# A change to a kernel

A Trainium2 kernel in raw Bass. Each change is traced through the code before it is run; then its result is given, and at the end why.

## The inputs

From the reference program:

~~~python
kernel_name = 'mk_flamingo_gated_d1_seqx_r8_7cd998'
~~~

The reference program's inputs, by name, type and shape:

~~~text
x: float32 [32, 56, 128]
ctx_1024: float32 [32, 1500, 128]
g_xattn: float32 [1]
g_ffn: float32 [1]
L0_xattn_qkv_w: float32 [384, 128]
L0_xattn_qkv_b: float32 [384]
L0_xattn_sa_out_w: float32 [128, 128]
L0_xattn_sa_out_b: float32 [128]
L0_xattn_in_proj_w: float32 [384, 128]
L0_xattn_in_proj_b: float32 [384]
L0_xattn_mha_out_w: float32 [128, 128]
L0_xattn_mha_out_b: float32 [128]
L0_xattn_lin1_w: float32 [512, 128]
L0_xattn_lin1_b: float32 [512]
L0_xattn_lin2_w: float32 [128, 512]
L0_xattn_lin2_b: float32 [128]
L0_xattn_ln1_g: float32 [128]
L0_xattn_ln1_b: float32 [128]
L0_xattn_ln2_g: float32 [128]
L0_xattn_ln2_b: float32 [128]
L0_xattn_ln3_g: float32 [128]
L0_xattn_ln3_b: float32 [128]
L0_ffn_router_w: float32 [4, 128, 4]
L0_ffn_router_b: float32 [4, 4]
L0_ffn_ln_g: float32 [4, 4, 128]
L0_ffn_ln_b: float32 [4, 4, 128]
L0_ffn_w1: float32 [4, 4, 128, 512]
L0_ffn_b1: float32 [4, 4, 512]
L0_ffn_w2: float32 [4, 4, 512, 128]
L0_ffn_b2: float32 [4, 4, 128]
~~~

## The kernel

This version passes the check below. Parts that the changes do not touch are left out, as marked.

~~~python
import concourse.bass as bass
from concourse import mybir
from contextlib import ExitStack
B, NQ, NKEY, C = 32, 56, 1500, 128
HEADS, HD = 8, 16
FF = 512
LAYERS, EXPERTS = 4, 4
TOK = B * NQ
P = 128
TP = PAIR = 2 * NQ
TILES = TOK // TP
KT, KP = 12, 125
QW = HEADS * NQ
STRIPS, SR = 4, 32
GROUPS, GT = 3, 4
KW = NKEY // GROUPS
CB = 8
CW = CB * NQ
CHUNKS = TOK // CW
CT = CW // TP
FT = FF // P
MS = 64.0
SQUARES = 9
COLUMNS = 10 + FT + LAYERS * EXPERTS
ROWS = 3 * P + LAYERS * EXPERTS + 2
EPS = 1e-5
WS = 64.0
def flamingo_block(nc, x, ctx_t, squares, columns, rows, dense, moe_columns, w1, w2, b2, out):
    f32, f16 = mybir.dt.float32, mybir.dt.float16
    ALU, ACT, AX = mybir.AluOpType, mybir.ActivationFunctionType, mybir.AxisListType
    add, sub, mul = ALU.add, ALU.subtract, ALU.mult
    es = ExitStack()
    with es:
        def sb(name, shape, dt=f32):
            return es.enter_context(nc.sbuf_tensor(name, shape, dt))
        def sem(name):
            return es.enter_context(nc.semaphore(name))
        ident = sb("ident", [P, P])
        ident_ms = sb("ident_ms", [P, P], f16)
        ones32 = sb("ones32", [P, P])
        scale_h = sb("scale_h", [P, P], f16)
        ones_w = sb("ones_w", [P, P], f16)
        ones_h = ones_w[:, 0:TP]
        neghalf = sb("neghalf", [P, CT])
# ... lines 45 to 73 left out
        at = [0]
        def early(words, dt=f32):
            v = q_region[:, at[0]:at[0] + words]
            at[0] += words
            return v if dt is f32 else v.bitcast(dt)
        k32 = [early(NKEY + 4) for i in range(2)]
        k16 = [early((NKEY + 4) // 2, f16) for i in range(2)]
        v_own = [early(KT * P).rearrange("p (t c) -> p t c", t=KT) for i in range(2)]
        probs = [early(GT * QW).rearrange("p (s n) -> p s n", s=STRIPS) for i in range(2)]
        t32 = [sb(f"t32_{i}", [P, NKEY]) for i in range(2)]
        qo = sb("qo", [P, B, PAIR])
        q16 = [sb(f"q16_{i}", [P, PAIR], f16) for i in range(2)]
        q32 = [sb(f"q32_{i}", [P, PAIR]) for i in range(2)]
        part_max = sb("part_max", [P, STRIPS, GROUPS])
        neg_max = sb("neg_max", [P, STRIPS])
        max_diag = sb("max_diag", [P, STRIPS, PAIR], f16)
        shift16 = [sb(f"shift16_{i}", [P, PAIR], f16) for i in range(2)]
        o_raw = sb("o_raw", [P, 2 * PAIR])
        inverse = sb("inverse", [P, PAIR])
        w1_raw = sb("w1_raw", [P, EXPERTS, FF])
        w2_raw = sb("w2_raw", [P, EXPERTS * FT, P])
        def region(chunk, words, dt=f32, at=0):
            v = q_region[:, chunk * CB * QW + at:chunk * CB * QW + at + words]
            return v if dt is f32 else v.bitcast(dt)
        EW, HW = EXPERTS * FF // 2, FT * CW
# ... lines 99 to 122 left out
        psum = es.enter_context(nc.psum_tensor("psum", [P, 8, 512], f32))
        bank = [psum[:, i, :] for i in range(8)]
# ... lines 125 to 128 left out
        consts_made, pool_step = sem("consts_made"), sem("pool_step")
# ... lines 130 to 132 left out
        y_tr, y_tr_evac, sa_mm, sa_added, z_tr, z_tr_evac = (sem(n) for n in ("y_tr", "y_tr_evac", "sa_mm", "sa_added", "z_tr", "z_tr_evac"))
        q_mm, q_done, q16_done, q32_done = sem("q_mm"), sem("q_done"), sem("q16_done"), sem("q32_done")
        k_mm, k_done, k16_done, v_mm, v_done = (sem(n) for n in ("k_mm", "k_done", "k16_done", "v_mm", "v_done"))
        max_mm, max_read, neg_ready, diag_ready, shift_mm, shift_ready = (
            sem(n) for n in ("max_mm", "max_read", "neg_ready", "diag_ready", "shift_mm", "shift_ready"))
        score_mm, prob_done, pv_mm, o_copied = (sem(n) for n in ("score_mm", "prob_done", "pv_mm", "o_copied"))
        inv_ready, ctx_done = sem("inv_ready"), sem("ctx_done")
        x_biased = sem("x_biased")
        ca_mm, ca_added, ca_back, x2_tr, x2_tr_evac = (sem(n) for n in ("ca_mm", "ca_added", "ca_back", "x2_tr", "x2_tr_evac"))
        ff_back = sem("ff_back")
# ... lines 143 to 153 left out
        LN_IN, LN_ONE, LN_TWO, LN_THREE, LN_OUTER = range(5)
        LN_SLOT = (0, 1, 0, 1, 2)
        BR = 32
        def chunk(c):
            return slice(CT * c, CT * (c + 1)) if is_int(c) else bass.ds(c * CT, CT)
        def tiles_of(bank_i):
            return bank[bank_i][0:TP, :].rearrange("p (t c) -> p t c", t=CT)
        def units_before(l, g, e):
            return g * EXPERTS + (CHUNKS * EXPERTS * l + e)
        def expert_groups(engine, body):
            for l in range(LAYERS):
                peeled = 2 if l == LAYERS - 1 else 1
                for g in range(peeled):
                    body(l, g)
                with engine.Fori(peeled, CHUNKS) as g:
                    body(l, g)
        def chained(engine, s, base):
            done = [0]
            def link(ins):
                done[0] += 1
                ins.then_inc(s, 1)
                engine.wait_ge(s, base + done[0])
            return link
        def router_terms(m):
            slot = m % 2 if is_int(m) and m < CHUNKS else 0
            return e_stds[0:TP, slot, :], lg_biases[0:TP, slot, :, :]
        def follower(l, g):
            if is_int(g, 0):
                return CHUNKS * l + CHUNKS - 1, l, CHUNKS - 1
            if l == LAYERS - 1:
                return None
            return g + (CHUNKS * (l + 1) - 1), l + 1, g - 1
        block = es.enter_context(nc.Block())
        def seq_pairs(engine, step):
            step(0, 0)
            step(1, 1)
            with engine.Fori(1, B // 2 - 1) as i:
                for par in range(2):
                    step(i * 2 + par, par)
            step(B - 2, 0)
            step(B - 1, 1)
        def is_int(b, v=None):
            return type(b) is int and (v is None or b == v)
        def one(v, b):
            return v[:, b, :] if is_int(b) else v[:, bass.ds(b, 1), :].rearrange("p o w -> p (o w)")
        K_BANKS, V_BANKS, SHIFT_BANK = (6, 7, 6), (6, 7, 5), 5
        M_BANKS = (5, 6, 7, 5, 6, 7, 5, 6, 5, 6, 7, 5)
        MAXES = STRIPS * GROUPS
        @block.sync
        def _(sp):
            x_v = x.rearrange("(t p) c -> p t c", p=TP)
            for c in range(CHUNKS):
                sp.dma_start(x_tm[0:TP, chunk(c), :], x_v[:, chunk(c), :]).then_inc(x_loaded[c], 16)
            for b in range(2):
                sp.dma_start(t32[b][:], ctx_t[b]).then_inc(t_loaded[b], 16)
            sp.dma_start(dense_s[:], dense).then_inc(w_loaded, 16)
            sp.dma_start(moe_columns_s[:], moe_columns).then_inc(moe_loaded, 16)
            sp.dma_start(w1_raw[:], w1[0]).then_inc(w1_loaded, 16)
            sp.dma_start(w2_raw[:], w2[0]).then_inc(w2_loaded, 16)
            for l in range(LAYERS):
                sp.wait_ge(b2_cleared, l + 1)
                for row in (0, BR):
                    sp.dma_start(b2_raw[l][row:row + 1, :], b2[l:l + 1, :]).then_inc(b2_loaded, 16)
            def load_t(b, par):
                if not is_int(b) or b >= 2:
                    sp.wait_ge(v_mm, (b - 1) * GROUPS)
                sp.dma_start(t32[par][:], ctx_t[b] if is_int(b) else ctx_t[bass.ds(b, 1), :, :].rearrange("o p n -> (o p) n")).then_inc(t_loaded[par], 16)
            with sp.Fori(1, B // 2) as i:
                for par in range(2):
                    load_t(i * 2 + par, par)
            for l in range(1, LAYERS):
                sp.wait_ge(w_split, 2 * EXPERTS * l - EXPERTS)
                sp.dma_start(w1_raw[:], w1[l]).then_inc(w1_loaded, 16)
                sp.wait_ge(w_split, 2 * EXPERTS * l)
                sp.dma_start(w2_raw[:], w2[l]).then_inc(w2_loaded, 16)
            out_v = out.rearrange("(t p) c -> p t c", p=TP)
            for g in range(CHUNKS):
                sp.wait_ge(out_ready, g + 1)
                sp.dma_start(out_v[:, chunk(g), :], x_tm[0:TP, chunk(g), :]).then_inc(out_stored, 16)
            sp.wait_ge(out_stored, 16 * CHUNKS)
        @block.gpsimd
        def _(pool):
            steps = [0]
            def step(ins):
                steps[0] += 1
                ins.then_inc(pool_step, 1)
                pool.wait_ge(pool_step, steps[0])
            step(nc.gpsimd.memset(ident[:], 0.0))
            step(nc.gpsimd.affine_select(out=ident[:], in_=ident[:], compare_op=ALU.not_equal, fill=1.0, base=0,
                                         pattern=[[-1, P]], channel_multiplier=1))
            nc.gpsimd.tensor_scalar(ident_ms[:], ident[:], 1.0 / MS, None, mul).then_inc(consts_made, 1)
            nc.gpsimd.memset(ones32[:], 1.0).then_inc(consts_made, 1)
            nc.gpsimd.memset(scale_h[:], MS / SR).then_inc(consts_made, 1)
            nc.gpsimd.memset(ones_w[:], 1.0).then_inc(consts_made, 1)
            for l in range(LAYERS):
                nc.gpsimd.memset(b2_raw[l][:, :], 0.0).then_inc(b2_cleared, 1)
            step(nc.gpsimd.memset(lower[:], 0.0))
            for e in range(1, EXPERTS):
                nc.gpsimd.memset(lower[:, e, 0:e], 1.0)
            nc.gpsimd.memset(gap[:], 0.0).then_inc(y_saved, 1)
            step(nc.gpsimd.memset(neghalf[:], -0.5))
            T = nc.gpsimd.tensor_tensor
            def scale(k, c):
                at = LN_SLOT[k], slice(CT * c, CT * (c + 1))
                pool.wait_ge(var_ready[k], c + 1)
                step(T(ln_scale[0:TP, *at], ln_var[0:TP, *at], neghalf[0:TP, :], ALU.pow))
                T(ln_shift[0:TP, *at], ln_neg[0:TP, *at], ln_scale[0:TP, *at], mul).then_inc(scale_ready[k], 1)
            for c in range(CHUNKS):
                scale(LN_IN, c)
# ... lines 263 to 278 left out
            def split_share(l, g):
                for k in (2 * g, 2 * g + 1):
                    split_piece(l, k)
# ... lines 282 to 291 left out
            def to_halves(b, par):
                for r in range(GROUPS):
                    pool.wait_ge(k_done, b * GROUPS + (r + 1))
                    keys = slice(r * KW, (r + 1) * KW)
                    T(k16[par][:, keys], k32[par][:, keys], ones32[:, 0:1].to_broadcast([P, KW]), mul).then_inc(k16_done, 1)
                    if r == 0:
                        pool.wait_ge(q_done, b // CB + 1 if is_int(b) else CHUNKS)
                        nc.gpsimd.tensor_copy(q16[par][:, :], one(qo, b)[:, 0:PAIR]).then_inc(q16_done, 1)
                nc.gpsimd.tensor_copy(q32[par][:, :], one(qo, b)[:, 0:PAIR]).then_inc(q32_done, 1)
            def sequence(b, par):
                if not (is_int(b) and b >= B - 2):
                    to_halves(b + 2, par)
                if is_int(b):
                    if b == 0:
                        split_ready(0)
                    for k in range(2):
                        split_piece(0, 2 * (b if b < 2 else b - (B - 4)) + k)
# ... lines 309 to 311 left out
            TS = nc.gpsimd.tensor_scalar
            E_LINKS = 6
# ... lines 314 to 367 left out
        def _(act):
            for dst, src in fold_loads:
                act.dma_start(dst, src).then_inc(fold_loaded, 16)
            def normalise(k, c, src, dst):
                act.wait_ge(scale_ready[k], c + 1)
                for i in range(CT):
                    t = CT * c + i
                    last = nc.scalar.activation(dst[0:TP, t, :], src(t, i), ACT.Identity, bias=ln_shift[0:TP, LN_SLOT[k], t:t + 1],
                                                scale=ln_scale[0:TP, LN_SLOT[k], t:t + 1])
                last.then_inc(normed[k], 1)
            def gained(c, bank_i, gain, s):
                a = {} if gain is None else {"scale": gain[:, 0:1], "bias": gain[:, 1:2]}
                nc.scalar.activation(f_t[:, c * CW:(c + 1) * CW], bank[bank_i][:, 0:CW], ACT.Identity, **a).then_inc(s, 1)
            def key_copy(b, par):
                for r in range(GROUPS):
                    act.wait_ge(k_mm, b * GROUPS + (r + 1))
                    nc.scalar.copy(k32[par][:, r * KW:(r + 1) * KW], bank[K_BANKS[r]][:, 0:KW]).then_inc(k_done, 1)
            def value_copy(b, par):
                for g in range(GROUPS):
                    act.wait_ge(v_mm, b * GROUPS + (g + 1))
                    nc.scalar.copy(v_own[par][0:KP, GT * g:GT * (g + 1), :],
                                   bank[V_BANKS[g]][0:KP, :].rearrange("p (t c) -> p t c", t=GT)).then_inc(v_done, 1)
            for c in range(CHUNKS):
                normalise(LN_IN, c, lambda t, i: x_tm[0:TP, t, :], y_tm)
            act.wait_ge(fold_loaded, 16 * len(fold_loads))
            nc.scalar.activation(gates, gates, ACT.Tanh).then_inc(gates_done, 1)
            act.wait_ge(w_loaded, 16)
            for s in range(CHUNKS + 2):
# ... lines 396 to 404 left out
                if 1 <= s <= CHUNKS:
                    act.wait_ge(z_tr, s)
                    gained(s - 1, 2, ln1_s, z_tr_evac)
            def probabilities(b, g, ring):
                act.wait_ge(score_mm, b * GROUPS + (g + 1))
                if not (is_int(b, 0) and g < 2):
                    act.wait_ge(pv_mm, b * GROUPS + (g - 1))
                nc.scalar.activation(probs[ring][0:KP, :, :], psum[0:KP, 0:STRIPS, 0:QW], ACT.Exp).then_inc(prob_done, 1)
            def copy_sums(b):
                act.wait_ge(pv_mm, b * GROUPS + GROUPS)
                if not is_int(b, 0):
                    act.wait_ge(ctx_done, b)
                nc.scalar.copy(o_raw[:, :], bank[4][:, 0:2 * PAIR]).then_inc(o_copied, 1)
            def sequence(b, par):
                probabilities(b, 0, par)
                if not is_int(b, 0):
                    copy_sums(b - 1)
                if not is_int(b, B - 1):
                    value_copy(b + 1, 1 - par)
                probabilities(b, 1, 1 - par)
                probabilities(b, 2, par)
                if not (is_int(b) and b >= B - 2):
                    key_copy(b + 2, par)
            seq_pairs(act, sequence)
            copy_sums(B - 1)
            def split_xt(m, g):
                act.wait_ge(xt_mm, m + 1)
                nc.scalar.copy(xt_hi[:, bass.ds(g * CW, CW)], bank[6][:, 0:CW]).then_inc(xthi_done, 1)
            def gate(m):
                act.wait_ge(gap_ready, m + 1)
                nc.scalar.activation(gap[0:TP], gap[0:TP], ACT.Tanh, scale=0.5).then_inc(gate_tanh, 1)
            def bank_tiles(i_bank):
                return lambda t, i: bank[i_bank][0:TP, i * P:(i + 1) * P]
# ... lines 438 to 495 left out
        def _(dve):
            steps = [0]
            def step(ins):
                steps[0] += 1
                ins.then_inc(vec_step, 1)
                dve.wait_ge(vec_step, steps[0])
            V = nc.vector
# ... lines 503 to 525 left out
            def queries(c):
                dve.wait_ge(q_mm, c + 1)
                for half in range(2):
                    last = V.tensor_scalar(qo[:, c * CB:(c + 1) * CB, half * NQ:(half + 1) * NQ],
                                           bank[3 + half][:, 0:CW].rearrange("p (b n) -> p b n", b=CB),
                                           bq_s[half], HD ** -0.5, add, mul)
                last.then_inc(q_done, 1)
            def maximum(b, k):
                dve.wait_ge(max_mm, b * MAXES + (k + 1))
                r, st = divmod(k, STRIPS)
                V.tensor_reduce(out=part_max[0:PAIR, st, r:r + 1], in_=bank[M_BANKS[k]][0:PAIR, 0:KW],
                                axis=AX.X, op=ALU.max).then_inc(max_read, 1)
            def shift(b, par):
                dve.wait_ge(max_read, b * MAXES + MAXES)
                V.tensor_reduce(out=neg_max[0:PAIR, :], in_=part_max[0:PAIR, :, :], axis=AX.X, op=ALU.max, negate=True).then_inc(neg_ready, 1)
                dve.wait_ge(neg_ready, b + 1)
                wide = [PAIR, STRIPS, PAIR]
                V.tensor_tensor(max_diag[0:PAIR, :, :], ident_ms[0:PAIR, None, 0:PAIR].to_broadcast(wide),
                                neg_max[0:PAIR, :, None].to_broadcast(wide), mul).then_inc(diag_ready, 1)
                dve.wait_ge(shift_mm, b + 1)
                V.tensor_copy(shift16[par][:, :], bank[SHIFT_BANK][:, 0:PAIR]).then_inc(shift_ready, 1)
            def fold_b1(l, bank_i):
                dve.wait_ge(b1_mm, l + 1)
                V.tensor_tensor(b1_fold[l % 2][:], bank[bank_i][:, 256:256 + EXPERTS * FT], b1_s[:, l, :], add).then_inc(b1_done, 1)
            dve.wait_ge(consts_made, 4)
            for s in range(CHUNKS + 2):
                if s < CHUNKS:
                    dve.wait_ge(normed[LN_IN], s + 1)
# ... lines 554 to 565 left out
                    V.tensor_scalar(g3_row, g3_row, gates[:, 0:1], None, mul)
                    V.tensor_scalar(b3_row, b3_row, gates[:, 0:1], None, mul).then_inc(rows_gated, 1)
            def divide(b):
                dve.wait_ge(o_copied, b + 1)
                V.reciprocal(inverse[:, :], o_raw[:, PAIR:2 * PAIR]).then_inc(inv_ready, 1)
                dve.wait_ge(inv_ready, b + 1)
                V.tensor_tensor(one(qo, b)[:, 0:PAIR], o_raw[:, 0:PAIR], inverse[:, :], mul).then_inc(ctx_done, 1)
            for k in range(MAXES):
                maximum(0, k)
            shift(0, 0)
            fold_b1(0, 0)
            def sequence(b, par):
                more = not is_int(b, B - 1)
                if more:
                    for k in range(8):
                        maximum(b + 1, k)
                if not is_int(b, 0):
                    divide(b - 1)
                if more:
                    for k in range(8, MAXES):
                        maximum(b + 1, k)
                    shift(b + 1, 1 - par)
            seq_pairs(dve, sequence)
            divide(B - 1)
            def to_residual(c, bank_i, bias, s):
                V.scalar_tensor_tensor(out=f_t[:, c * CW:(c + 1) * CW], in0=bank[bank_i][:, 0:CW], scalar=bias[:, 0:1],
                                       in1=f_t[:, c * CW:(c + 1) * CW], op0=add, op1=add).then_inc(s, 1)
            def bank_tiles(i_bank):
                return lambda t, i: bank[i_bank][0:TP, i * P:(i + 1) * P]
            def outer_residual(c):
                dve.wait_ge(normed[LN_THREE], c + 1)
                z, xc = z_tm[0:TP, chunk(c), :], x_tm[0:TP, chunk(c), :]
                step(V.tensor_tensor(z, z, g3_row[0:TP, None, :].to_broadcast([TP, CT, P]), mul))
                if c == 0:
                    dve.wait_ge(x_biased, 1)
                step(V.tensor_tensor(xc, xc, z, add))
                variances(LN_OUTER, c, lambda t, i: x_tm[0:TP, t, :])
            def e_statistics(m, src):
                if not is_int(m, 0):
                    dve.wait_ge(e_normed, m)
                for i in range(CT):
                    last = V.bn_stats(e_stats_s[0:TP, i, :], src(i))
                last.then_inc(e_stats, 1)
            def split_xt(m, g):
                dve.wait_ge(xthi_done, m + 1)
                V.tensor_tensor(xt_lo[:, bass.ds(g * CW, CW)], bank[6][:, 0:CW], xt_hi[:, bass.ds(g * CW, CW)], sub).then_inc(xtlo_done, 1)
            RANK_LINKS, WEIGH_LINKS = 9, 2
# ... lines 613 to 635 left out
            def weigh_experts(m, g):
                link = chained(dve, route_step, m * (RANK_LINKS + WEIGH_LINKS) + RANK_LINKS)
                dve.wait_ge(gate_tanh, m + 1)
                link(V.tensor_tensor(best[a], best[a], gap[a, :, None].to_broadcast(te), mul))
                link(V.tensor_tensor(best[a], best[a], picked[a], add))
                d = comb_s[a, g, :, :] if is_int(g) else comb_s[a, bass.ds(g, 1), :, :].rearrange("p o t e -> p (o t) e")
                V.tensor_scalar(d, best[a], 0.5 / WS, None, mul).then_inc(comb_ready, 1)
            def output_bias(l):
                if l == 0:
                    dve.wait_ge(b2_loaded, 16 * 2 * LAYERS)
                rows = slice(0, P)
                step(V.tensor_scalar(b2_raw[l][rows, :], b2_raw[l][rows, :], WS, None, mul))
                step(V.tensor_copy(b2_parts[l][rows, :], b2_raw[l][rows, :]))
                V.tensor_tensor(b2_parts[l][BR:BR + 1, :], b2_raw[l][BR:BR + 1, :], b2_parts[l][BR:BR + 1, :], sub).then_inc(b2_ready, 1)
            def dense_residual(c):
                dve.wait_ge(ff2_mm, c + 1)
                to_residual(c, 2, l2b_s, ff2_added)
                dve.wait_ge(ff_back, c + 1)
                variances(LN_THREE, c, bank_tiles(5))
# ... lines 655 to 678 left out
            def low_parts(l, g, e):
                u, par = units_before(l, g, e), e % 2
                dve.wait_ge(hhi_done, u + 1)
                V.tensor_tensor(h_lo[par], h32[par], h_hi[par], sub).then_inc(hlo_done, 1)
# ... lines 683 to 701 left out
            def finish(g):
                V.scalar_tensor_tensor(out=x_tm[0:TP, chunk(g), :], in0=y_grp[0:TP],
                                       scalar=gates[0:TP, 1:2], in1=x_tm[0:TP, chunk(g), :], op0=mul, op1=add).then_inc(out_ready, 1)
# ... lines 705 to 744 left out
        def _(pe):
            def mm(dst, lhs, rhs, start=True, stop=True):
                return nc.tensor.matmul(dst, lhs, rhs, start=start, stop=stop)
            pe.wait_ge(fold_loaded, 16 * len(fold_loads))
            pe.wait_ge(consts_made, 4)
            mm(bank[3][:, 0:128], sa_wv_s, sa_wot_s)
            mm(bank[3][:, 128:256], sa_bv_s[:, 0:1].to_broadcast([P, P]), sa_wot_s)
            mm(bank[3][:, 256:257], wot_s, bv_s[:])
            last = mm(bank[3][:, 260:276], ones32[:], rw_s)
            last.then_inc(folds_mm, 1)
            def to_features(c, src, bank_i, s):
                for i in range(CT):
                    last = nc.tensor.transpose(bank[bank_i][:, i * TP:(i + 1) * TP], src[0:TP, CT * c + i, :], ident[0:TP, 0:TP])
                last.then_inc(s, 1)
            def to_tokens(c, bank_i, s):
                for i in range(CT):
                    t = CT * c + i
                    last = nc.tensor.transpose(bank[bank_i][0:TP, i * P:(i + 1) * P], f_t[:, t * TP:(t + 1) * TP], ident[:])
                last.then_inc(s, 1)
            def queries(c):
                if c == 0:
                    pe.wait_ge(folds_done, 2)
                else:
                    pe.wait_ge(q_done, c)
                for half in range(2):
                    last = mm(bank[3 + half][:, 0:CW], wq_s[half], f_t[:, c * CW:(c + 1) * CW])
                last.then_inc(q_mm, 1)
            def key_rows(b, par, r):
                if r == 0:
                    pe.wait_ge(t_loaded[par], 16 * (b // 2 + 1) if is_int(b) else (b - par) * 8 + 16)
                mm(bank[K_BANKS[r]][:, 0:KW], wk_s, t32[par][:, r * KW:(r + 1) * KW]).then_inc(k_mm, 1)
            def value_tiles(b, par, g):
                for i in range(GT):
                    t = GT * g + i
                    last = mm(bank[V_BANKS[g]][0:KP, i * P:(i + 1) * P], t32[par][:, t * KP:(t + 1) * KP], wv_s)
                last.then_inc(v_mm, 1)
            def maximum(b, par, k):
                r, st = divmod(k, STRIPS)
                rows = slice(st * SR, (st + 1) * SR)
                if k == 0:
                    pe.wait_ge(q16_done, b + 1)
                if st == 0:
                    pe.wait_ge(k16_done, b * GROUPS + (r + 1))
                mm(bank[M_BANKS[k]][0:PAIR, 0:KW], q16[par][rows, :], k16[par][rows, r * KW:(r + 1) * KW]).then_inc(max_mm, 1)
            def spread_shift(b):
                pe.wait_ge(diag_ready, b + 1)
                for st in range(STRIPS):
                    last = mm(bank[SHIFT_BANK][st * SR:(st + 1) * SR, 0:PAIR], ones_w[0:PAIR, 0:SR], max_diag[0:PAIR, st, :])
                last.then_inc(shift_mm, 1)
            def scores(b, par, g):
                if g == 0:
                    pe.wait_ge(q32_done, b + 1)
                    pe.wait_ge(shift_ready, b + 1)
                if not (is_int(b, 0) and g == 0):
                    pe.wait_ge(prob_done, b * GROUPS + g)
                for st in range(STRIPS):
                    rows = slice(st * SR, (st + 1) * SR)
                    nc.tensor.matmul(bank[st][0:KP, 0:QW].rearrange("p (t n) -> p t n", t=GT), scale_h[rows, 0:KP],
                                     shift16[par][rows, None, :].to_broadcast([SR, GT, PAIR]), start=True, stop=False)
                for i in range(GT):
                    t = GT * g + i
                    for st in range(STRIPS):
                        rows = slice(st * SR, (st + 1) * SR)
                        last = mm(bank[st][0:KP, i * PAIR:(i + 1) * PAIR], k32[par][rows, t * KP:(t + 1) * KP],
                                  q32[par][rows, :], False, i == GT - 1)
                last.then_inc(score_mm, 1)
            def weighted(b, par, g, ring):
                pe.wait_ge(prob_done, b * GROUPS + (g + 1))
                if g == 0:
                    pe.wait_ge(v_done, b * GROUPS + GROUPS)
                    if not is_int(b, 0):
                        pe.wait_ge(o_copied, b)
                for i in range(GT):
                    t = GT * g + i
                    for st in range(STRIPS):
                        out_rows, p = slice(st * SR, (st + 1) * SR), probs[ring][0:KP, st, i * PAIR:(i + 1) * PAIR]
                        nc.tensor.matmul(bank[4][out_rows, 0:PAIR], v_own[par][0:KP, t, out_rows], p,
                                         start=t == 0, stop=t == KT - 1, skip_group_check=True)
                    for st in range(STRIPS):
                        out_rows, p = slice(st * SR, (st + 1) * SR), probs[ring][0:KP, st, i * PAIR:(i + 1) * PAIR]
                        last = nc.tensor.matmul(bank[4][out_rows, PAIR:2 * PAIR], ones32[0:KP, 0:SR], p,
                                                start=False, stop=t == KT - 1, skip_group_check=True)
                last.then_inc(pv_mm, 1)
            def fold_b1(l, bank_i, k0=0, k1=EXPERTS * FT):
                if k0 == 0:
                    pe.wait_ge(w1_loaded, 16 * (l + 1))
                    if l == 0:
                        pe.wait_ge(moe_loaded, 16)
                for k in range(k0, k1):
                    e, q = divmod(k, FT)
                    last = mm(bank[bank_i][:, 256 + k:257 + k], w1_raw[:, e, q * P:(q + 1) * P],
                              moe_b_s[:, EXPERTS * l + e:EXPERTS * l + e + 1])
                if k1 == EXPERTS * FT:
                    last.then_inc(b1_mm, 1)
            for s in range(CHUNKS + 2):
# ... lines 840 to 848 left out
                    queries(s - 2)
                if 1 <= s <= 2:
                    for r in range(GROUPS):
                        if s == 2 or r == 2:
                            pe.wait_ge(k_done, GROUPS + 1 if s == 2 and r == 2 else (GROUPS, GROUPS - 1, 1)[r])
                        key_rows(s - 1, s - 1, r)
                if s == 3:
                    for g in range(GROUPS):
                        if g == 0:
                            pe.wait_ge(k_done, 2 * GROUPS)
                        value_tiles(0, 0, g)
                if s < CHUNKS:
                    pe.wait_ge(y_tr_evac, s + 1)
                    if s:
# ... lines 863 to 869 left out
                    if s > 1:
                        pe.wait_ge(z_tr_evac, s - 1)
                    to_features(s - 1, z_tm, 2, z_tr)
            M_BEFORE = (None, None, None, 0, 1, 2, 3, 4, 6, 7, 5, 8)
            pe.wait_ge(v_done, GROUPS)
            for k in range(MAXES):
                if k >= 3:
                    pe.wait_ge(max_read, M_BEFORE[k] + 1)
                maximum(0, 0, k)
            fold_b1(0, 0)
            pe.wait_ge(max_read, MAXES)
            spread_shift(0)
            pe.wait_ge(b1_done, 1)
            pe.wait_ge(q_done, CHUNKS)
            def sequence(b, par):
                more, keys = not is_int(b, B - 1), not (is_int(b) and b >= B - 2)
                read = lambda k: pe.wait_ge(max_read, (b + 1) * MAXES + (k + 1))
                scores(b, par, 0)
                if more:
                    pe.wait_ge(shift_ready, b + 1)
                    maximum(b + 1, 1 - par, 0)
                    pe.wait_ge(k_done, b * GROUPS + 2 * GROUPS)
                    maximum(b + 1, 1 - par, 1)
                    maximum(b + 1, 1 - par, 2)
                    read(0)
                    maximum(b + 1, 1 - par, 3)
                if not is_int(b, 0):
                    weighted(b - 1, 1 - par, 2, 1 - par)
                if more:
                    for g in range(GROUPS):
                        read(g + 1)
                        value_tiles(b + 1, 1 - par, g)
                scores(b, par, 1)
                if more:
                    for k in range(4, 8):
                        if k < 7:
                            pe.wait_ge(v_done, b * GROUPS + (GROUPS + k - 3))
                        else:
                            read(4)
                        maximum(b + 1, 1 - par, k)
                weighted(b, par, 0, par)
                scores(b, par, 2)
                if more:
                    for k in range(8, MAXES):
                        if k < 10:
                            read(k - 2)
                        elif k == 10:
                            read(5)
                        else:
                            read(8)
                        maximum(b + 1, 1 - par, k)
                weighted(b, par, 1, 1 - par)
                if keys:
                    for r in range(2):
                        read(9 + r)
                        key_rows(b + 2, par, r)
                if more:
                    read(11)
                    spread_shift(b + 1)
                if keys:
                    pe.wait_ge(k_done, b * GROUPS + (2 * GROUPS + 1))
                    key_rows(b + 2, par, 2)
            seq_pairs(pe, sequence)
            weighted(B - 1, 1, 2, 1)
            def project(c, k0, k1):
                if k0 == 0:
                    pe.wait_ge(ctx_done, (c + 1) * CB)
                    if c:
                        pe.wait_ge(ca_added, c)
                for k in range(k0, k1):
                    last = mm(bank[0][:, 0:CW], wo_s[k], qo[:, c * CB:(c + 1) * CB, k * NQ:(k + 1) * NQ], k == 0, k == 1)
                if k1 == 2:
                    last.then_inc(ca_mm, 1)
            project(0, 0, 2)
            def transposes_e(m, g):
                pe.wait_ge(e_normed, m + 1)
                if not is_int(m, 0):
                    pe.wait_ge(xtlo_done, m)
                for i in range(CT):
                    last = nc.tensor.transpose(bank[6][:, i * TP:(i + 1) * TP], z_grp[0:TP, i, :], ident[0:TP, 0:TP])
                last.then_inc(xt_mm, 1)
# ... lines 951 to 1060 left out
_OUT = (B, NQ, C)
def kernel(**inputs):
# ... lines 1063 to 1069 left out
    ctx, out_w = a["ctx_1024"], a["L0_xattn_mha_out_w"]
    def own_heads(w, half):
        keep = _np.arange(C) // HD % 2 == half
        return _np.where(keep, w, _np.zeros_like(w))
    layout = {
        "x": a["x"].reshape(TOK, C),
        "ctx_t": ctx.transpose(0, 2, 1),
        "squares": _np.stack([qkv_w[2 * C:3 * C], a["L0_xattn_sa_out_w"].T, out_w.T,
                              own_heads(in_w[0:C].T, 0), own_heads(in_w[0:C].T, 1), in_w[C:2 * C].T, in_w[2 * C:3 * C].T]
                             + [own_heads(out_w, half).T for half in range(2)], 1),
        "columns": _np.concatenate([_np.stack([
            qkv_b[2 * C:3 * C], in_b[2 * C:3 * C], a["L0_xattn_mha_out_b"], a["L0_xattn_lin2_b"],
            a["L0_xattn_ln1_g"], a["L0_xattn_ln1_b"], a["L0_xattn_ln2_g"], a["L0_xattn_ln2_b"],
# ... lines 1083 to 1097 left out
    for name, v in layout.items():
        v = _np.ascontiguousarray(v)
        arrays[f"in_{name}"] = v
        args.append(nc.dram_tensor(f"in_{name}", v.shape, _mybir.dt.from_np(v.dtype), kind="ExternalInput").ap())
    args.append(nc.dram_tensor("out", (TOK, C), _mybir.dt.float32, kind="ExternalOutput").ap())
# ... lines 1103 to 1106 left out
~~~

## The check

Each version is built for the chip and then run in the instruction-level simulator with its race detector on. The run must end, and the outputs must be finite and agree with the reference within bounds. A version can fail by a data race, a semaphore race, a deadlock, NaN or inf, wrong values, a read of memory that it has not written, or a refusal by the build. The simulator fills memory that was never written with NaN and refuses most reads of bytes that still belong to an earlier tile.

## Change 1, to the kernel above

~~~diff
--- before.py
+++ after.py
@@ -36,8 +36,8 @@
         def sem(name):
             return es.enter_context(nc.semaphore(name))
         ident = sb("ident", [P, P])
-        ident_ms = sb("ident_ms", [P, P], f16)
         ones32 = sb("ones32", [P, P])
+        swap = sb("swap", [P, P])
         scale_h = sb("scale_h", [P, P], f16)
         ones_w = sb("ones_w", [P, P], f16)
         ones_h = ones_w[:, 0:TP]
@@ -78,7 +78,7 @@
             return v if dt is f32 else v.bitcast(dt)
         k32 = [early(NKEY + 4) for i in range(2)]
         k16 = [early((NKEY + 4) // 2, f16) for i in range(2)]
-        v_own = [early(KT * P).rearrange("p (t c) -> p t c", t=KT) for i in range(2)]
+        v_own = [early(KT * 2 * P).rearrange("p (t h w) -> p t h w", t=KT, h=HEADS) for i in range(2)]
         probs = [early(GT * QW).rearrange("p (s n) -> p s n", s=STRIPS) for i in range(2)]
         t32 = [sb(f"t32_{i}", [P, NKEY]) for i in range(2)]
         qo = sb("qo", [P, B, PAIR])
@@ -86,9 +86,8 @@
         q32 = [sb(f"q32_{i}", [P, PAIR]) for i in range(2)]
         part_max = sb("part_max", [P, STRIPS, GROUPS])
         neg_max = sb("neg_max", [P, STRIPS])
-        max_diag = sb("max_diag", [P, STRIPS, PAIR], f16)
         shift16 = [sb(f"shift16_{i}", [P, PAIR], f16) for i in range(2)]
-        o_raw = sb("o_raw", [P, 2 * PAIR])
+        o_raw = sb("o_raw", [P, PAIR])
         inverse = sb("inverse", [P, PAIR])
         w1_raw = sb("w1_raw", [P, EXPERTS, FF])
         w2_raw = sb("w2_raw", [P, EXPERTS * FT, P])
@@ -133,10 +132,10 @@
         y_tr, y_tr_evac, sa_mm, sa_added, z_tr, z_tr_evac = (sem(n) for n in ("y_tr", "y_tr_evac", "sa_mm", "sa_added", "z_tr", "z_tr_evac"))
         q_mm, q_done, q16_done, q32_done = sem("q_mm"), sem("q_done"), sem("q16_done"), sem("q32_done")
         k_mm, k_done, k16_done, v_mm, v_done = (sem(n) for n in ("k_mm", "k_done", "k16_done", "v_mm", "v_done"))
-        max_mm, max_read, neg_ready, diag_ready, shift_mm, shift_ready = (
-            sem(n) for n in ("max_mm", "max_read", "neg_ready", "diag_ready", "shift_mm", "shift_ready"))
+        max_mm, max_read, neg_ready, shift_mm, shift_ready = (
+            sem(n) for n in ("max_mm", "max_read", "neg_ready", "shift_mm", "shift_ready"))
         score_mm, prob_done, pv_mm, o_copied = (sem(n) for n in ("score_mm", "prob_done", "pv_mm", "o_copied"))
-        inv_ready, ctx_done = sem("inv_ready"), sem("ctx_done")
+        own_mm, inv_ready, ctx_done = sem("own_mm"), sem("inv_ready"), sem("ctx_done")
         x_biased = sem("x_biased")
         ca_mm, ca_added, ca_back, x2_tr, x2_tr_evac = (sem(n) for n in ("ca_mm", "ca_added", "ca_back", "x2_tr", "x2_tr_evac"))
         ff_back = sem("ff_back")
@@ -196,8 +195,8 @@
             return type(b) is int and (v is None or b == v)
         def one(v, b):
             return v[:, b, :] if is_int(b) else v[:, bass.ds(b, 1), :].rearrange("p o w -> p (o w)")
-        K_BANKS, V_BANKS, SHIFT_BANK = (6, 7, 6), (6, 7, 5), 5
-        M_BANKS = (5, 6, 7, 5, 6, 7, 5, 6, 5, 6, 7, 5)
+        K_BANKS, V_BANKS, SHIFT_BANK = (7, 7, 6), (7, 7, 7), 5
+        M_BANKS = (5, 6) * 6
         MAXES = STRIPS * GROUPS
         @block.sync
         def _(sp):
@@ -241,10 +240,13 @@
             step(nc.gpsimd.memset(ident[:], 0.0))
             step(nc.gpsimd.affine_select(out=ident[:], in_=ident[:], compare_op=ALU.not_equal, fill=1.0, base=0,
                                          pattern=[[-1, P]], channel_multiplier=1))
-            nc.gpsimd.tensor_scalar(ident_ms[:], ident[:], 1.0 / MS, None, mul).then_inc(consts_made, 1)
             nc.gpsimd.memset(ones32[:], 1.0).then_inc(consts_made, 1)
             nc.gpsimd.memset(scale_h[:], MS / SR).then_inc(consts_made, 1)
             nc.gpsimd.memset(ones_w[:], 1.0).then_inc(consts_made, 1)
+            upper = ident[:, :].rearrange("p (s a x) -> p s a x", s=STRIPS, a=2)[:, :, 1:2, :].to_broadcast([P, STRIPS, 2, HD])
+            nc.gpsimd.tensor_copy(swap[:, :].rearrange("p (s a x) -> p s a x", s=STRIPS, a=2), upper).then_inc(consts_made, 1)
+            for i in range(2):
+                nc.gpsimd.memset(v_own[i][0:KP, :, :, HD:SR], 1.0).then_inc(consts_made, 1)
             for l in range(LAYERS):
                 nc.gpsimd.memset(b2_raw[l][:, :], 0.0).then_inc(b2_cleared, 1)
             step(nc.gpsimd.memset(lower[:], 0.0))
@@ -385,8 +387,8 @@
             def value_copy(b, par):
                 for g in range(GROUPS):
                     act.wait_ge(v_mm, b * GROUPS + (g + 1))
-                    nc.scalar.copy(v_own[par][0:KP, GT * g:GT * (g + 1), :],
-                                   bank[V_BANKS[g]][0:KP, :].rearrange("p (t c) -> p t c", t=GT)).then_inc(v_done, 1)
+                    nc.scalar.copy(v_own[par][0:KP, GT * g:GT * (g + 1), :, 0:HD],
+                                   bank[V_BANKS[g]][0:KP, :].rearrange("p (t h w) -> p t h w", t=GT, h=HEADS)).then_inc(v_done, 1)
             for c in range(CHUNKS):
                 normalise(LN_IN, c, lambda t, i: x_tm[0:TP, t, :], y_tm)
             act.wait_ge(fold_loaded, 16 * len(fold_loads))
@@ -414,7 +416,7 @@
                 act.wait_ge(pv_mm, b * GROUPS + GROUPS)
                 if not is_int(b, 0):
                     act.wait_ge(ctx_done, b)
-                nc.scalar.copy(o_raw[:, :], bank[4][:, 0:2 * PAIR]).then_inc(o_copied, 1)
+                nc.scalar.copy(o_raw[:, :], bank[4][:, 0:PAIR]).then_inc(o_copied, 1)
             def sequence(b, par):
                 probabilities(b, 0, par)
                 if not is_int(b, 0):
@@ -538,16 +540,12 @@
             def shift(b, par):
                 dve.wait_ge(max_read, b * MAXES + MAXES)
                 V.tensor_reduce(out=neg_max[0:PAIR, :], in_=part_max[0:PAIR, :, :], axis=AX.X, op=ALU.max, negate=True).then_inc(neg_ready, 1)
-                dve.wait_ge(neg_ready, b + 1)
-                wide = [PAIR, STRIPS, PAIR]
-                V.tensor_tensor(max_diag[0:PAIR, :, :], ident_ms[0:PAIR, None, 0:PAIR].to_broadcast(wide),
-                                neg_max[0:PAIR, :, None].to_broadcast(wide), mul).then_inc(diag_ready, 1)
                 dve.wait_ge(shift_mm, b + 1)
-                V.tensor_copy(shift16[par][:, :], bank[SHIFT_BANK][:, 0:PAIR]).then_inc(shift_ready, 1)
+                V.tensor_scalar(shift16[par][:, :], bank[SHIFT_BANK][:, 0:PAIR], 1.0 / MS, None, mul).then_inc(shift_ready, 1)
             def fold_b1(l, bank_i):
                 dve.wait_ge(b1_mm, l + 1)
                 V.tensor_tensor(b1_fold[l % 2][:], bank[bank_i][:, 256:256 + EXPERTS * FT], b1_s[:, l, :], add).then_inc(b1_done, 1)
-            dve.wait_ge(consts_made, 4)
+            dve.wait_ge(consts_made, 6)
             for s in range(CHUNKS + 2):
                 if s < CHUNKS:
                     dve.wait_ge(normed[LN_IN], s + 1)
@@ -566,9 +564,10 @@
                     V.tensor_scalar(g3_row, g3_row, gates[:, 0:1], None, mul)
                     V.tensor_scalar(b3_row, b3_row, gates[:, 0:1], None, mul).then_inc(rows_gated, 1)
             def divide(b):
+                dve.wait_ge(own_mm, b + 1)
+                V.reciprocal(inverse[:, :], bank[SHIFT_BANK][:, P:P + PAIR]).then_inc(inv_ready, 1)
+                dve.wait_ge(inv_ready, b + 1)
                 dve.wait_ge(o_copied, b + 1)
-                V.reciprocal(inverse[:, :], o_raw[:, PAIR:2 * PAIR]).then_inc(inv_ready, 1)
-                dve.wait_ge(inv_ready, b + 1)
                 V.tensor_tensor(one(qo, b)[:, 0:PAIR], o_raw[:, 0:PAIR], inverse[:, :], mul).then_inc(ctx_done, 1)
             for k in range(MAXES):
                 maximum(0, k)
@@ -577,14 +576,11 @@
             def sequence(b, par):
                 more = not is_int(b, B - 1)
                 if more:
-                    for k in range(8):
+                    for k in range(MAXES):
                         maximum(b + 1, k)
+                    shift(b + 1, 1 - par)
                 if not is_int(b, 0):
                     divide(b - 1)
-                if more:
-                    for k in range(8, MAXES):
-                        maximum(b + 1, k)
-                    shift(b + 1, 1 - par)
             seq_pairs(dve, sequence)
             divide(B - 1)
             def to_residual(c, bank_i, bias, s):
@@ -746,7 +742,7 @@
             def mm(dst, lhs, rhs, start=True, stop=True):
                 return nc.tensor.matmul(dst, lhs, rhs, start=start, stop=stop)
             pe.wait_ge(fold_loaded, 16 * len(fold_loads))
-            pe.wait_ge(consts_made, 4)
+            pe.wait_ge(consts_made, 6)
             mm(bank[3][:, 0:128], sa_wv_s, sa_wot_s)
             mm(bank[3][:, 128:256], sa_bv_s[:, 0:1].to_broadcast([P, P]), sa_wot_s)
             mm(bank[3][:, 256:257], wot_s, bv_s[:])
@@ -773,11 +769,12 @@
                 if r == 0:
                     pe.wait_ge(t_loaded[par], 16 * (b // 2 + 1) if is_int(b) else (b - par) * 8 + 16)
                 mm(bank[K_BANKS[r]][:, 0:KW], wk_s, t32[par][:, r * KW:(r + 1) * KW]).then_inc(k_mm, 1)
-            def value_tiles(b, par, g):
-                for i in range(GT):
+            def value_tiles(b, par, g, i0=0, i1=GT):
+                for i in range(i0, i1):
                     t = GT * g + i
                     last = mm(bank[V_BANKS[g]][0:KP, i * P:(i + 1) * P], t32[par][:, t * KP:(t + 1) * KP], wv_s)
-                last.then_inc(v_mm, 1)
+                if i1 == GT:
+                    last.then_inc(v_mm, 1)
             def maximum(b, par, k):
                 r, st = divmod(k, STRIPS)
                 rows = slice(st * SR, (st + 1) * SR)
@@ -787,9 +784,10 @@
                     pe.wait_ge(k16_done, b * GROUPS + (r + 1))
                 mm(bank[M_BANKS[k]][0:PAIR, 0:KW], q16[par][rows, :], k16[par][rows, r * KW:(r + 1) * KW]).then_inc(max_mm, 1)
             def spread_shift(b):
-                pe.wait_ge(diag_ready, b + 1)
+                pe.wait_ge(neg_ready, b + 1)
                 for st in range(STRIPS):
-                    last = mm(bank[SHIFT_BANK][st * SR:(st + 1) * SR, 0:PAIR], ones_w[0:PAIR, 0:SR], max_diag[0:PAIR, st, :])
+                    last = mm(bank[SHIFT_BANK][st * SR:(st + 1) * SR, 0:PAIR], neg_max[0:PAIR, st:st + 1].to_broadcast([PAIR, SR]),
+                              ident[0:PAIR, 0:PAIR])
                 last.then_inc(shift_mm, 1)
             def scores(b, par, g):
                 if g == 0:
@@ -808,23 +806,25 @@
                         last = mm(bank[st][0:KP, i * PAIR:(i + 1) * PAIR], k32[par][rows, t * KP:(t + 1) * KP],
                                   q32[par][rows, :], False, i == GT - 1)
                 last.then_inc(score_mm, 1)
-            def weighted(b, par, g, ring):
-                pe.wait_ge(prob_done, b * GROUPS + (g + 1))
-                if g == 0:
-                    pe.wait_ge(v_done, b * GROUPS + GROUPS)
-                    if not is_int(b, 0):
-                        pe.wait_ge(o_copied, b)
-                for i in range(GT):
+            def weighted(b, par, g, ring, i0=0, i1=GT):
+                if i0 == 0:
+                    pe.wait_ge(prob_done, b * GROUPS + (g + 1))
+                    if g == 0:
+                        pe.wait_ge(v_done, b * GROUPS + GROUPS)
+                        if not is_int(b, 0):
+                            pe.wait_ge(o_copied, b)
+                for i in range(i0, i1):
                     t = GT * g + i
-                    for st in range(STRIPS):
-                        out_rows, p = slice(st * SR, (st + 1) * SR), probs[ring][0:KP, st, i * PAIR:(i + 1) * PAIR]
-                        nc.tensor.matmul(bank[4][out_rows, 0:PAIR], v_own[par][0:KP, t, out_rows], p,
-                                         start=t == 0, stop=t == KT - 1, skip_group_check=True)
-                    for st in range(STRIPS):
-                        out_rows, p = slice(st * SR, (st + 1) * SR), probs[ring][0:KP, st, i * PAIR:(i + 1) * PAIR]
-                        last = nc.tensor.matmul(bank[4][out_rows, PAIR:2 * PAIR], ones32[0:KP, 0:SR], p,
-                                                start=False, stop=t == KT - 1, skip_group_check=True)
-                last.then_inc(pv_mm, 1)
+                    for half in range(2):
+                        for st in range(STRIPS):
+                            last = nc.tensor.matmul(bank[4][st * SR:(st + 1) * SR, half * NQ:(half + 1) * NQ], v_own[par][0:KP, t, 2 * st + half, :],
+                                                    probs[ring][0:KP, st, i * PAIR + half * NQ:i * PAIR + (half + 1) * NQ],
+                                                    start=t == 0 and half == 0, stop=t == KT - 1, skip_group_check=True)
+                if i1 == GT:
+                    last.then_inc(pv_mm, 1)
+            def swap_sums(b):
+                pe.wait_ge(o_copied, b + 1)
+                mm(bank[SHIFT_BANK][:, P:P + PAIR], swap[:, :], o_raw[:, :]).then_inc(own_mm, 1)
             def fold_b1(l, bank_i, k0=0, k1=EXPERTS * FT):
                 if k0 == 0:
                     pe.wait_ge(w1_loaded, 16 * (l + 1))
@@ -849,13 +849,19 @@
                     queries(s - 2)
                 if 1 <= s <= 2:
                     for r in range(GROUPS):
-                        if s == 2 or r == 2:
-                            pe.wait_ge(k_done, GROUPS + 1 if s == 2 and r == 2 else (GROUPS, GROUPS - 1, 1)[r])
+                        if s == 2 and r == 0:
+                            pe.wait_ge(k_done, GROUPS - 1)
+                        elif r == 1:
+                            pe.wait_ge(k_done, (s - 1) * GROUPS + 1)
+                        elif s == 2:
+                            pe.wait_ge(k_done, GROUPS)
                         key_rows(s - 1, s - 1, r)
                 if s == 3:
                     for g in range(GROUPS):
                         if g == 0:
                             pe.wait_ge(k_done, 2 * GROUPS)
+                        else:
+                            pe.wait_ge(v_done, g)
                         value_tiles(0, 0, g)
                 if s < CHUNKS:
                     pe.wait_ge(y_tr_evac, s + 1)
@@ -870,67 +876,67 @@
                     if s > 1:
                         pe.wait_ge(z_tr_evac, s - 1)
                     to_features(s - 1, z_tm, 2, z_tr)
-            M_BEFORE = (None, None, None, 0, 1, 2, 3, 4, 6, 7, 5, 8)
-            pe.wait_ge(v_done, GROUPS)
             for k in range(MAXES):
-                if k >= 3:
-                    pe.wait_ge(max_read, M_BEFORE[k] + 1)
+                if k >= 2:
+                    pe.wait_ge(max_read, k - 1)
                 maximum(0, 0, k)
             fold_b1(0, 0)
-            pe.wait_ge(max_read, MAXES)
             spread_shift(0)
             pe.wait_ge(b1_done, 1)
             pe.wait_ge(q_done, CHUNKS)
             def sequence(b, par):
                 more, keys = not is_int(b, B - 1), not (is_int(b) and b >= B - 2)
-                read = lambda k: pe.wait_ge(max_read, (b + 1) * MAXES + (k + 1))
+                def maxima(k):
+                    if k == 0:
+                        if not (is_int(b) and b < 2):
+                            pe.wait_ge(inv_ready, b - 1)
+                        pe.wait_ge(k_done, b * GROUPS + 2 * GROUPS)
+                    else:
+                        pe.wait_ge(max_read, (b + 1) * MAXES + k)
+                    maximum(b + 1, 1 - par, k)
+                    maximum(b + 1, 1 - par, k + 1)
                 scores(b, par, 0)
                 if more:
-                    pe.wait_ge(shift_ready, b + 1)
-                    maximum(b + 1, 1 - par, 0)
-                    pe.wait_ge(k_done, b * GROUPS + 2 * GROUPS)
-                    maximum(b + 1, 1 - par, 1)
-                    maximum(b + 1, 1 - par, 2)
-                    read(0)
-                    maximum(b + 1, 1 - par, 3)
+                    maxima(0)
                 if not is_int(b, 0):
                     weighted(b - 1, 1 - par, 2, 1 - par)
                 if more:
-                    for g in range(GROUPS):
-                        read(g + 1)
-                        value_tiles(b + 1, 1 - par, g)
+                    value_tiles(b + 1, 1 - par, 0, 0, 2)
+                    maxima(2)
+                    value_tiles(b + 1, 1 - par, 0, 2, 4)
                 scores(b, par, 1)
                 if more:
-                    for k in range(4, 8):
-                        if k < 7:
-                            pe.wait_ge(v_done, b * GROUPS + (GROUPS + k - 3))
-                        else:
-                            read(4)
-                        maximum(b + 1, 1 - par, k)
-                weighted(b, par, 0, par)
+                    maxima(4)
+                    pe.wait_ge(v_done, b * GROUPS + (GROUPS + 1))
+                    value_tiles(b + 1, 1 - par, 1)
+                weighted(b, par, 0, par, 0, 2)
+                if more:
+                    maxima(6)
+                weighted(b, par, 0, par, 2, 4)
+                if more:
+                    pe.wait_ge(v_done, b * GROUPS + (GROUPS + 2))
+                    value_tiles(b + 1, 1 - par, 2)
+                    maxima(8)
                 scores(b, par, 2)
+                if keys:
+                    pe.wait_ge(v_done, b * GROUPS + 2 * GROUPS)
+                    key_rows(b + 2, par, 0)
                 if more:
-                    for k in range(8, MAXES):
-                        if k < 10:
-                            read(k - 2)
-                        elif k == 10:
-                            read(5)
-                        else:
-                            read(8)
-                        maximum(b + 1, 1 - par, k)
+                    maxima(10)
                 weighted(b, par, 1, 1 - par)
                 if keys:
-                    for r in range(2):
-                        read(9 + r)
-                        key_rows(b + 2, par, r)
+                    pe.wait_ge(k_done, b * GROUPS + (2 * GROUPS + 1))
+                    key_rows(b + 2, par, 1)
                 if more:
-                    read(11)
                     spread_shift(b + 1)
+                if not is_int(b, 0):
+                    swap_sums(b - 1)
                 if keys:
-                    pe.wait_ge(k_done, b * GROUPS + (2 * GROUPS + 1))
                     key_rows(b + 2, par, 2)
             seq_pairs(pe, sequence)
             weighted(B - 1, 1, 2, 1)
+            pe.wait_ge(inv_ready, B - 1)
+            swap_sums(B - 1)
             def project(c, k0, k1):
                 if k0 == 0:
                     pe.wait_ge(ctx_done, (c + 1) * CB)
@@ -1071,12 +1077,17 @@
     def own_heads(w, half):
         keep = _np.arange(C) // HD % 2 == half
         return _np.where(keep, w, _np.zeros_like(w))
+    def own_rows(half):
+        w, at = _np.zeros((P, C), out_w.dtype), out_w.T.reshape(4, 2, HD, C)
+        for st in range(4):
+            w[32 * st:32 * st + HD] = at[st, half]
+        return w
     layout = {
         "x": a["x"].reshape(TOK, C),
         "ctx_t": ctx.transpose(0, 2, 1),
         "squares": _np.stack([qkv_w[2 * C:3 * C], a["L0_xattn_sa_out_w"].T, out_w.T,
                               own_heads(in_w[0:C].T, 0), own_heads(in_w[0:C].T, 1), in_w[C:2 * C].T, in_w[2 * C:3 * C].T]
-                             + [own_heads(out_w, half).T for half in range(2)], 1),
+                             + [own_rows(half) for half in range(2)], 1),
         "columns": _np.concatenate([_np.stack([
             qkv_b[2 * C:3 * C], in_b[2 * C:3 * C], a["L0_xattn_mha_out_b"], a["L0_xattn_lin2_b"],
             a["L0_xattn_ln1_g"], a["L0_xattn_ln1_b"], a["L0_xattn_ln2_g"], a["L0_xattn_ln2_b"],
~~~

### Trace

1. The diff, hunk by hunk.
 - `ident_ms` goes and `swap` [128,128] f32 comes.
 - `v_own` doubles to `KT * 2 * P` words, viewed "p t h w".
 - `max_diag` goes and `o_raw` halves.
 - Semaphore `diag_ready` goes and `own_mm` comes.
 - Banks become K (7,7,6), V (7,7,7), M (5,6)*6; shift stays in 5.
 - Pool builds `swap` and fills columns HD:SR of `v_own` with ones; `consts_made` reaches 6.
 - ACT `value_copy` writes 0:HD; `copy_sums` copies 112 columns.
 - DVE `shift` loses the diagonal, `divide` reads bank 5, and `sequence` is reordered.
 - PE: consts wait 6, split `value_tiles`, new `spread_shift`, `weighted` and `swap_sums`, prologue waits, a rewritten `sequence`, and a tail wait.
 - Host: `own_rows` replaces `own_heads` for the output weights.

2. Shapes and space. 3072/(12*8) gives w = 32. Early words: 3008 + 1504 + 6144 + 3584 = 14240. `region` addresses chunks of 8*448 = 3584 words, and four chunks make 14336. The allocation and the other users of `q_region` are left out, so nothing is concluded about aliasing in words 11168 to 14240.

3. Constants. Is `swap` right? swap[k, 32s+16a+x] = ident[k, 32s+16+x], so each output row of a strip takes the strip's row 16+x. `ident` is finished by waited `step` calls. Increments: ones32, scale_h, ones_w, swap and two memsets make 6, matching both printed waits. The ones in `v_own` are therefore written before PE reads them.

4. Attention values. Head 2*st+half supplies 32 stationary columns: 16 values and 16 ones. Strip rows 0..15 become the weighted value and 16..31 the sum. Half 0 at t=0 has start and clears its bank 4 quadrant; half 1 at t=0 finds clear bits and overwrites, as the Trainium skill's PSUM page states. Later t accumulate. `own_rows` puts weights at 32*st..+15 and zeros elsewhere, so the sum rows contribute nothing. Closed.

5. Shift. out[m,n] = neg_max[n,st], scaled by 1/64, then 32 rows times 64/32 give -max. The broadcast stationary is fp32 in SBUF, and the output starts at partitions 0, 32, 64, 96. `neg_max` is rewritten only after DVE has waited on `shift_mm`. Dropping `diag_ready` is covered by `neg_ready`, which follows all 12 maxima. Closed.

6. Banks 7 and 6. At middle b=5, `maxima(0)` waits k_done 21, all copies of b+1=6, before value tiles use bank 7. Groups 1 and 2 wait v_done 19 and 20; `key_rows(7,..,0)` waits 21; row 1 waits k_done 22. Row 2, in bank 6, follows `spread_shift`, whose neg_ready covers the read of maximum 11. For b=0, the removed `pe.wait_ge(v_done, GROUPS)` leaves bank 7's first reuse dependent on where ACT runs `value_copy(0)`, which is partly left out; not judged.

7. Deadlock? At b=5 ACT runs probabilities(5,0), copy_sums(4), value_copy(6), probabilities(5,1), (5,2), key_copy(7). PE supplies scores 0, weighted(4,2), value tile 0, scores 1, value tiles 1 and 2, scores 2 and key row 0 in that order. `value_copy(6)` can complete before scores 2 needs prob_done 17. weighted(5,0) finishes before probabilities(5,2) needs pv_mm 16. copy_sums(4) needs ctx_done 4, given by divide(3) in the previous DVE sequence, whose swap_sums(3) PE issued in its previous sequence. No cycle is seen.

8. Beside the maxima, bank 5 has two tenants: the shift in columns 0:112 and the sums in 128:240. Can their accesses on different engines overlap? PE at the end of a middle sequence:
 `spread_shift(b + 1)`
 `swap_sums(b - 1)`
The second waits only `pe.wait_ge(o_copied, b + 1)` with its own argument; for b=5 that is o_copied 5. ACT does copy_sums(4) right after probabilities(5,0). PE's earlier `weighted(5, par, 1, ..)` waits prob_done 17, which ACT gives after copy_sums(4), so o_copied 5 is already met. `swap_sums(4)` therefore goes out directly behind `spread_shift(6)`.

9. DVE meanwhile, in shift(6), does `dve.wait_ge(shift_mm, b + 1)`, value 7, then `V.tensor_scalar(shift16[par][:, :], bank[SHIFT_BANK][:, 0:PAIR], ...)`, reading all 128 partitions of bank 5. That wait is released by the last `spread_shift(6)` matmul, the moment PE proceeds to the 128-partition write into bank 5. Is there a closing wait? `shift_ready` 7 is first awaited by PE in `scores(6, .., 0)`, after swap_sums(4). `inv_ready` in `maxima(0)` orders the older reciprocal only. `own_mm` orders the later reciprocal after the swap, not the shift read before it. Nothing orders write and read.

10. Do disjoint columns excuse it? The Trainium skill's PSUM page says that a TensorE write and a VectorE read in one bank and 32-partition quadrant collide even at disjoint columns, raise an error and mostly return wrong read data; it asks for guarding by bank. Both accesses cover all four quadrants. Byte for byte they are disjoint, so a purely byte-level detector would be silent, but the check counts a PSUM bank conflict as a data race.

11. First occurrence: b=1, spread_shift(2) then swap_sums(0), and every sequence through b=30. At b=31 `more` is false. The tail `pe.wait_ge(inv_ready, B - 1)` guards the last swap against reciprocal 30. The other bank 5 meetings close: maxima(0) follows the shift_ready wait in scores and `inv_ready` b-1.

12. Weighing. Arithmetic, counts and the printed slot waits hold. The unordered pair in bank 5, PE writing the sums while DVE reads the shift, is met from b=1 and follows from issue order on almost any schedule. The remaining doubts are bank granularity of the detector, the first reuse of bank 7 and the hidden `q_region` aliases. The forecast is a PSUM bank conflict reported as a data race.

Verdict before the run: it fails with a data race (chance of passing: 27 in 100).

### Result

The version failed with a data race.

~~~text
PsumBankConflict: PSUM bank conflict (core 0): DVE READ(psum) and the earlier PE WRITE(psum) both use PSUM bank 5, partitions 0-31, and nothing orders them: the earlier instruction is PE instruction #452 and engine DVE is only synchronized with PE instructions through #451.
Prior Instruction I-4794 :  PE Matmult wait:S[o_copied]>=1 out=[dt.float32@psum_set+2688:[[4096, 128], [1, 112]]] in=[dt.float32@o_raw_set:[[112, 128], [1, 112]], dt.float32@swap_set:[[128, 128], [1, 128]]] start_tensor_calc=True stop_tensor_calc=True tile_size=(128, 128) tile_position=(0, 0)  update:S[own_mm]++1
Current Instruction I-2244 : DVE TensorScalarPtr wait:S[shift_mm]>=3 out=[dt.float16@shift16_0_set:[[112, 128], [1, 112]]] in=[dt.float32@psum_set+2560:[[4096, 128], [1, 112]], 0.015625] op0=AluOpType.mult reverse0=False op1=AluOpType.bypass reverse1=False apply_transpose=False is_tensor_scalar_addr=False is_scalar_tensor_tensor=False is_tensor_tensor_scan=False negate_second_output=False  update:S[shift_ready]++1
~~~

## Trying a fix

Steps 8 and 9 found this. PE #452, waiting on `o_copied` 1, is `swap_sums(0)`, its offset 2688 being column 128 of bank 5. The DVE read at 2560, waiting on `shift_mm` 3, is `shift(2, 0)`. PE must first wait for that shift's `shift_ready`.

~~~diff
--- before.py
+++ after.py
@@ -931,4 +931,6 @@
                     spread_shift(b + 1)
                 if not is_int(b, 0):
+                    if more:
+                        pe.wait_ge(shift_ready, b + 2)
                     swap_sums(b - 1)
                 if keys:
~~~

`shift(b + 1)` raises `shift_ready` to b + 2 after its bank 5 read, so the swap write now follows it. DVE runs that shift before `divide(b - 1)`, and it needs only matmuls already issued, so no cycle arises. At b = 31 `scores` has already waited for 32. The printed tail wait and `inv_ready` order the reciprocals. What remains is the first reuse of bank 7, a hidden alias of the enlarged early space or a late numeric fault. Chance of passing: 80 in 100.

The patched version passed the check.

The pass confirms that the added wait orders the pair wherever the check looked; the patched version was not run on a chip. It cures the fault and keeps the change, but gives up PE's chance to issue the swap and `key_rows(b + 2, par, 2)` before DVE's shift copy. Placing the swap directly behind the next `scores(.., 0)` would order it by the `shift_ready` wait that is already there. At b = 31 `o_copied` 31 orders reciprocal 29, not the `inv_ready` waits.

## Why change 1 failed

The rule that decides the case is in the message and in the Trainium skill's PSUM page, and the two agree: accesses by two engines are kept apart by bank and quadrant, even at disjoint bytes.

In the first kernel the sums stayed in bank 4, and PE's next bank 5 write followed a `shift_ready` wait.

A chip can raise an error and return wrong data too, where two such accesses overlap in time.

The trace in hindsight. Steps 8 to 10 decided it, and step 11 placed the first meeting at b=1, as the message shows.

The message settles step 12's doubt whether the detector works by bank. Steps 2 and 6 left `q_region` sharing and the first reuse of bank 7 open because lines are left out. The patched version keeps both as they were, and the check found no fault there; from the printed lines alone both stay open.

To carry over. When a change places a second result in unused columns of a PSUM bank, check each new access to that bank, reads and writes alike, against every access of another engine to the same bank and quadrant that may still be pending. A semaphore raised by an earlier matmul does not cover a later one.
